# A change to a kernel

A Trainium2 kernel in Tile. Each change is traced through the code before it is run; then its result is given, and at the end why.

## The inputs

From the reference program:

~~~python
kernel_name = 'mk_seq_postln_d2_jaxref_r4_1926a8'
~~~

The reference program's inputs, by name, type and shape:

~~~text
L0_attn_x: float32 [4, 1024, 256]
L0_attn_conv_weight: float32 [256, 1, 4]
L0_attn_conv_bias: float32 [256]
L0_attn_Wr_w: float32 [256, 256]
L0_attn_Wr_b: float32 [256]
L0_attn_Wi_w: float32 [256, 256]
L0_attn_Wi_b: float32 [256]
L0_attn_log_a: float32 [256]
L0_attn_out_w: float32 [256, 256]
L0_attn_norm_w: float32 [256]
L0_ffn_W1: float32 [256, 1024]
L0_ffn_b1: float32 [1024]
L0_ffn_W2: float32 [1024, 256]
L0_ffn_b2: float32 [256]
L1_attn_in_proj_w: float32 [512, 256]
L1_attn_conv_w: float32 [256, 1, 4]
L1_attn_conv_b: float32 [256]
L1_attn_x_proj_w: float32 [33, 256]
L1_attn_dt_proj_w: float32 [256, 1]
L1_attn_dt_proj_b: float32 [256]
L1_attn_A_log: float32 [256, 16]
L1_attn_out_proj_w: float32 [256, 256]
L1_ffn_w1: float32 [256, 1024]
L1_ffn_b1: float32 [1024]
L1_ffn_w2: float32 [1024, 256]
L1_ffn_b2: float32 [256]
~~~

## The kernel

This version passes the check below. Lines that stand in the diff are not repeated here, as marked.

~~~python
from contextlib import ExitStack
import concourse.bass as bass
import concourse.tile as tile
from concourse import mybir
from concourse.masks import make_identity
from concourse._compat import with_exitstack
F32 = mybir.dt.float32
F32R = mybir.dt.float32r
AF = mybir.ActivationFunctionType
ALU = mybir.AluOpType
P = 128
D = 256
T = 512
NS = 4
INTER = 1024
# ... lines 16 to 21 stand in the diff
    tc: tile.TileContext,
    x: bass.AP,
    conv0_w: bass.AP,
    conv0_b: bass.AP,
    wrT: bass.AP,
    wr_b: bass.AP,
    wiT: bass.AP,
    wi_b: bass.AP,
    log_a: bass.AP,
    out_wT: bass.AP,
    norm_w: bass.AP,
    f0_w1: bass.AP,
    f0_b1: bass.AP,
    f0_w2: bass.AP,
    f0_b2: bass.AP,
    in_projT: bass.AP,
    conv1_w: bass.AP,
    conv1_b: bass.AP,
    x_projT: bass.AP,
    dt_w: bass.AP,
    dt_b: bass.AP,
    a_log: bass.AP,
    out_projT: bass.AP,
    f1_w1: bass.AP,
    f1_b1: bass.AP,
    f1_w2: bass.AP,
    f1_b2: bass.AP,
    out: bass.AP,
# ... lines 50 to 71 stand in the diff
    G.memset(mhalf, -0.5)
    lnhalf = ctile([P, 1], "lnhalf")
# ... lines 74 to 118 stand in the diff
    V.tensor_scalar(sp3, sp, 0.25, 1.0 / 3.0, op0=ALU.mult, op1=ALU.add)
    V.tensor_tensor(sp3, sp3, sp, ALU.mult)
    V.scalar_tensor_tensor(sp3, sp3, 0.5, sp, op0=ALU.add, op1=ALU.mult)
    V.scalar_tensor_tensor(sp3, sp3, 1.0, sp, op0=ALU.add, op1=ALU.mult)
    V.tensor_tensor(sp3, sp3, sp2, ALU.subtract)
    V.tensor_scalar(near, la, 4.0, None, op0=ALU.is_gt)
    V.tensor_tensor(sp3, sp3, near, ALU.mult)
    V.tensor_tensor(sp2, sp2, sp3, ALU.add)
    V.tensor_scalar(rate, sp2, -8.0, -1e-30, op0=ALU.mult, op1=ALU.min)
# ... lines 128 to 205 stand in the diff
        for a, b in ((0, 0), (0, 1), (1, 0)):
# ... lines 207 to 423 stand in the diff
        for n in range(NST):
# ... lines 425 to 448 stand in the diff
                        V.tensor_scalar(acc[:, s, :], pt[:, q, :], ct[:, s, n : n + 1], None, op0=ALU.mult)
# ... lines 450 to 534 stand in the diff
    import numpy as np
    g = {k: np.asarray(v) for k, v in inputs.items()}
    xp = g["L1_attn_x_proj_w"]
    nst = (xp.shape[0] - 1) // 2
    xp = np.concatenate([xp[2 * nst :], xp[: 2 * nst]], axis=0)
    return [
        ("x", g["L0_attn_x"]),
        ("conv0_w", g["L0_attn_conv_weight"][:, 0, :]),
        ("conv0_b", g["L0_attn_conv_bias"]),
        ("wrT", g["L0_attn_Wr_w"].T),
        ("wr_b", g["L0_attn_Wr_b"]),
        ("wiT", g["L0_attn_Wi_w"].T),
        ("wi_b", g["L0_attn_Wi_b"]),
        ("log_a", g["L0_attn_log_a"]),
        ("out_wT", g["L0_attn_out_w"].T),
        ("norm_w", g["L0_attn_norm_w"]),
        ("f0_w1", g["L0_ffn_W1"]),
        ("f0_b1", g["L0_ffn_b1"]),
        ("f0_w2", g["L0_ffn_W2"]),
        ("f0_b2", g["L0_ffn_b2"]),
        ("in_projT", g["L1_attn_in_proj_w"].T),
        ("conv1_w", g["L1_attn_conv_w"][:, 0, :]),
        ("conv1_b", g["L1_attn_conv_b"]),
        ("x_projT", xp.T),
        ("dt_w", g["L1_attn_dt_proj_w"][:, 0]),
        ("dt_b", g["L1_attn_dt_proj_b"]),
        ("a_log", g["L1_attn_A_log"]),
        ("out_projT", g["L1_attn_out_proj_w"].T),
        ("f1_w1", g["L1_ffn_w1"]),
        ("f1_b1", g["L1_ffn_b1"]),
        ("f1_w2", g["L1_ffn_w2"]),
        ("f1_b2", g["L1_ffn_b2"]),
    ]
def kernel(**inputs):
    import numpy as _np
    import concourse.bacc as _bacc
    import concourse.tile as _tile
    from concourse import mybir as _mybir
    from concourse.bass_utils import run_bass_kernel_spmd as _run
    nc = _bacc.Bacc("TRN2", target_bir_lowering=False, num_devices=1)
    arrays, args = {}, []
    for name, a in _layout(inputs):
        a = _np.ascontiguousarray(a)
        arrays[f"in_{name}_dram"] = a
        args.append(nc.dram_tensor(f"in_{name}_dram", a.shape, _mybir.dt.from_np(a.dtype), kind="ExternalInput").ap())
# ... lines 580 to 586 stand in the diff
~~~

## The check

Each version is built for the chip and then run in the instruction-level simulator with its race detector on. The run must end, and the outputs must be finite and agree with the reference within bounds. A version can fail by a data race, a semaphore race, a deadlock, NaN or inf, wrong values, a read of memory that it has not written, or a refusal by the build. The simulator fills memory that was never written with NaN and refuses most reads of bytes that still belong to an earlier tile. Tile gives a tile its slot at its first write; tiles of one tag take their slots in the order in which the code first writes them, while other ready work may be reordered; a deadlock over slots is found when the kernel is built.

## Change 1, to the kernel above

~~~diff
--- before.py
+++ after.py
@@ -16,6 +16,10 @@
 NI = INTER // P
 NST = 16
 LE_SET = "natural_log_exp_and_others"
+VERBOSE = False
+FIRST=[512,512]
+LAST=[512,512]
+HBUFS = 8
 @with_exitstack
 def kernel_body(
     ctx: ExitStack,
@@ -50,22 +54,38 @@
 ):
     nc = tc.nc
     NB, L, _ = x.shape
-    NHALF = L // T
-    NBLK = NB * NHALF
     cp = ctx.enter_context(tc.tile_pool(name="const", bufs=1))
     wk = ctx.enter_context(tc.tile_pool(name="work", bufs=2))
     ps = ctx.enter_context(tc.tile_pool(name="psum", bufs=2, space=bass.MemoryType.PSUM))
     dr = ctx.enter_context(tc.tile_pool(name="dram", bufs=2, space=bass.MemoryType.DRAM))
     V, S, G, TE = nc.vector, nc.scalar, nc.gpsimd, nc.tensor
+    blocks = []
+    for b in range(NB):
+        cuts = [T] * (L // T)
+        if b == 0:
+            cuts = FIRST
+        elif b == NB - 1:
+            cuts = LAST
+        t0 = 0
+        for n in cuts:
+            blocks.append((b, t0, n))
+            t0 += n
+    NBLK = len(blocks)
     def ctile(shape, name, dt=F32):
         return cp.tile(shape, dt, tag=name, name=name)
     uid = [0]
     def wtile(shape, tag, bufs, dt=F32):
         uid[0] += 1
         return wk.tile(shape, dt, tag=tag, name=f"{tag}_{uid[0]}", bufs=bufs)
-    def ptile(shape, tag="mm", bufs=4):
+    def ptile(shape, tag, bufs=2):
         uid[0] += 1
         return ps.tile(shape, F32, tag=tag, name=f"{tag}_{uid[0]}", bufs=bufs)
+    def load_x(k):
+        b, t0, n = blocks[k]
+        xn = wtile([P, NS, D], "xn", 1)
+        nc.sync.dma_start(xn[:, : n // P, :], x[b, t0 : t0 + n, :].rearrange("(s p) d -> p s d", p=P))
+        return xn
+    xn_first = load_x(0)
     ident = ctile([P, P], "ident")
     make_identity(nc, ident)
     mhalf = ctile([P, NS], "mhalf")
@@ -74,45 +94,47 @@
     G.memset(lnhalf, -0.6931471805599453)
     tiny = ctile([P, 1], "tiny")
     G.memset(tiny, 1e-18)
-    def load_vec(src, name, n=2):
+    def load_vec(src, name, n=2, q=None):
         t = ctile([P, n], name)
-        nc.sync.dma_start(t, src.rearrange("(c p) -> p c", p=P))
+        (q or nc.sync).dma_start(t, src.rearrange("(c p) -> p c", p=P))
         return t
-    def load_mat(src, name, eng=None):
+    def load_mat(src, name, q=None):
         k, m = src.shape
         t = ctile([P, k // P, m], name)
-        (eng or nc.sync).dma_start(t, src.rearrange("(c p) m -> p c m", p=P))
+        (q or nc.sync).dma_start(t, src.rearrange("(c p) m -> p c m", p=P))
         return t
+    la = load_vec(log_a, "la", q=nc.scalar)
     c0w = ctile([P, 2, 4], "c0w")
     nc.sync.dma_start(c0w, conv0_w.rearrange("(c p) k -> p c k", p=P))
     c0b = load_vec(conv0_b, "c0b")
-    la = load_vec(log_a, "la")
+    wr_sb = load_mat(wrT, "wr_sb", q=nc.scalar)
     rb = load_vec(wr_b, "rb")
     ib = load_vec(wi_b, "ib")
-    wr_sb = load_mat(wrT, "wr_sb")
     wi_sb = load_mat(wiT, "wi_sb")
     ow_sb = load_mat(out_wT, "ow_sb")
     nw = ctile([P, D], "nw")
     nc.sync.dma_start(nw, norm_w.partition_broadcast(P))
     V.tensor_scalar(rb, rb, 0.5, None, op0=ALU.mult)
     V.tensor_scalar(ib, ib, 0.5, None, op0=ALU.mult)
+    def ln_group():
+        return tc.keep_in_program_order(S.preload_act_table_set(LE_SET))
     sp = ctile([P, 2], "sp")
     sp2 = ctile([P, 2], "sp2")
     sp3 = ctile([P, 2], "sp3")
+    near = ctile([P, 2], "near")
     rate = ctile([P, 2], "rate")
     rate_h = ctile([P, 2], "rate_h")
     clip_r = ctile([P, 2], "clip_r")
     clip_s = ctile([P, 2], "clip_s")
+    S.preload_act_table_set(LE_SET)
     S.activation(sp, la, AF.Abs)
     S.activation(sp, sp, AF.Exp, scale=-1.0)
-    S.preload_act_table_set(LE_SET)
     S.activation(sp2, sp, AF.Ln, bias=1.0)
     V.tensor_scalar(sp3, sp, 1.0, -1.0, op0=ALU.add, op1=ALU.add)
     V.tensor_tensor(sp3, sp, sp3, ALU.subtract)
     V.tensor_tensor(sp2, sp2, sp3, ALU.add)
     V.tensor_scalar(sp3, la, -1.0, 0.0, op0=ALU.mult, op1=ALU.max)
     V.tensor_tensor(sp2, sp2, sp3, ALU.add)
-    near = ctile([P, 2], "near")
     V.tensor_scalar(near, sp, 1.0, None, op0=ALU.add)
     V.reciprocal(sp, near)
     V.tensor_scalar(sp, sp, -1.0, 1.0, op0=ALU.mult, op1=ALU.add)
@@ -128,78 +150,90 @@
     V.tensor_scalar(rate_h, rate, 0.5, None, op0=ALU.mult)
     V.tensor_scalar(sp3, rate, -1.0, None, op0=ALU.mult)
     V.reciprocal(sp2, sp3)
-    V.tensor_scalar(clip_r, sp2, 32.23619130191664, None, op0=ALU.mult)
+    V.tensor_scalar(clip_r, sp2, 32.23619130191664, -1.0, op0=ALU.mult, op1=ALU.add)
     V.tensor_scalar(clip_s, sp2, 160.0, None, op0=ALU.mult)
-    def split(src, name, tag):
+    def split(src, name, eng):
         k, m = src.shape
-        kc = k // P
-        hi = ctile([P, kc, m], name + "h", F32R)
-        lo = ctile([P, kc, m], name + "l", F32R)
-        for c in range(kc):
-            st = wtile([P, NI, T], "hid", 1)
-            st = st.rearrange("p a b -> p (a b)")[:, :m]
-            nc.sync.dma_start(st, src[c * P : (c + 1) * P, :])
-            G.tensor_copy(hi[:, c, :], st)
-            V.tensor_tensor(lo[:, c, :], st, hi[:, c, :].bitcast(F32), ALU.subtract)
+        hi = ctile([P, k // P, m], name + "h", F32R)
+        lo = ctile([P, k // P, m], name + "l", F32R)
+        for c in range(k // P):
+            for at in range(0, m, T):
+                st = wtile([P, T], "hid", HBUFS)
+                nc.sync.dma_start(st, src[c * P : (c + 1) * P, at : at + T])
+                h, l = hi[:, c, at : at + T], lo[:, c, at : at + T]
+                (eng.copy if eng is S else eng.tensor_copy)(h, st)
+                V.tensor_tensor(l, st, h.bitcast(F32), ALU.subtract)
         return hi, lo
+    ones = ctile([33, P], "ones", F32R)
     def bias_rows(src, name):
-        st = ctile([1, D], name + "s")
-        nc.sync.dma_start(st, src.rearrange("(o d) -> o d", o=1))
-        return st
-    W1 = [None, None]
-    W2 = [None, None]
-    B1 = [None, None]
-    B2 = [None, None]
-    def load_ffn(i, w1, b1, w2, b2):
-        W1[i] = split(w1, f"w1_{i}", "st")
-        B1[i] = load_vec(b1, f"b1_{i}", NI)
-        W2[i] = load_mat(w2, f"w2_{i}")
-        t = ctile([P, D], f"b2_{i}")
-        nc.sync.dma_start(t, b2.partition_broadcast(P))
-        B2[i] = t
-    load_ffn(0, f0_w1, f0_b1, f0_w2, f0_b2)
-    ip_hi, ip_lo = split(in_projT, "ip", "st")
-    c1w = ctile([P, 2, 4], "c1w")
-    nc.sync.dma_start(c1w, conv1_w.rearrange("(c p) k -> p c k", p=P))
-    c1b = load_vec(conv1_b, "c1b")
-    xp_w = load_mat(x_projT, "xp_w")
-    V.tensor_scalar(xp_w, xp_w, 0.5, None, op0=ALU.mult)
-    dtw = load_vec(dt_w, "dtw")
-    dtb = load_vec(dt_b, "dtb")
-    a_sb = ctile([P, 2, NST], "a_sb")
-    nc.sync.dma_start(a_sb, a_log.rearrange("(c p) n -> p c n", p=P))
-    S.activation(a_sb, a_sb, AF.Exp)
-    V.tensor_scalar(a_sb, a_sb, -1.0, None, op0=ALU.mult)
-    op_sb = load_mat(out_projT, "op_sb")
-    load_ffn(1, f1_w1, f1_b1, f1_w2, f1_b2)
+        t = ctile([33, D], name, F32R)
+        st = wtile([P, T], "c_t", 2)
+        hi = wtile([P, T], "c_e", 2, F32R)
+        G.memset(st[:33, 0:D], 0.0)
+        V.tensor_copy(t, st[:33, 0:D])
+        nc.sync.dma_start(st[0:1, 0:D], src.rearrange("(o d) -> o d", o=1))
+        nc.sync.dma_start(st[32:33, 0:D], src.rearrange("(o d) -> o d", o=1))
+        V.tensor_copy(t[0:1, :], st[0:1, 0:D])
+        V.tensor_copy(hi[32:33, 0:D], st[32:33, 0:D])
+        V.tensor_tensor(t[32:33, :], st[32:33, 0:D], hi[32:33, 0:D].bitcast(F32), ALU.subtract)
+        return t
+    W1, B1, W2, B2 = [None, None], [None, None], [None, None], [None, None]
+    IP, xp_w, dtw, dtb, a_sb, c1w, c1b, op_sb = ([None] for _ in range(8))
+    def weights_1():
+        W1[0] = split(f0_w1, "w1_0", S)
+        B1[0] = load_vec(f0_b1, "b1_0", NI)
+        W2[0] = load_mat(f0_w2, "w2_0", q=nc.scalar)
+        fill = wtile([P, T], "dtB", 1)
+        G.memset(fill[:33, :P], 1.0)
+        V.tensor_copy(ones, fill[:33, :P])
+        B2[0] = bias_rows(f0_b2, "b2_0")
+        IP[0] = split(in_projT, "ip", G)
+        c1w[0] = ctile([P, 2, 4], "c1w")
+        nc.sync.dma_start(c1w[0], conv1_w.rearrange("(c p) k -> p c k", p=P))
+        c1b[0] = load_vec(conv1_b, "c1b")
+        xp_w[0] = load_mat(x_projT, "xp_w")
+        V.tensor_scalar(xp_w[0], xp_w[0], 0.5, None, op0=ALU.mult)
+        dtw[0] = load_vec(dt_w, "dtw")
+        dtb[0] = load_vec(dt_b, "dtb")
+        a_sb[0] = ctile([P, 2, NST], "a_sb")
+        nc.sync.dma_start(a_sb[0], a_log.rearrange("(c p) n -> p c n", p=P))
+        S.activation(a_sb[0], a_sb[0], AF.Exp)
+        V.tensor_scalar(a_sb[0], a_sb[0], -1.0, None, op0=ALU.mult)
+    def weights_2():
+        op_sb[0] = load_mat(out_projT, "op_sb")
+        W1[1] = split(f1_w1, "w1_1", G)
+        B1[1] = load_vec(f1_b1, "b1_1", NI)
+        W2[1] = load_mat(f1_w2, "w2_1")
+        B2[1] = bias_rows(f1_b2, "b2_1")
     state = ctile([P, 2, NST], "state")
     carry_h = ctile([P, 2], "carry_h")
     carry_s = ctile([P, 2], "carry_s")
     halo0 = ctile([P, 2, 3], "halo0")
     halo1 = ctile([P, 2, 3], "halo1")
-    def layernorm_stats(v, mv, s):
-        st = wtile([P, 6], "bnst", 4)
+    def layernorm_stats(v, mv, s, mm):
+        st = wtile([P, 6], "bnst" + mm, 4)
         V.bn_stats(st, v[:, s, :])
         V.bn_aggr(mv[:, s, :], st)
-    def layernorm_fin(v, mv, dst):
-        nm = wtile([P, NS], "nm", 3)
-        rs = wtile([P, NS], "rs", 3)
-        G.tensor_scalar(nm, mv[:, :, 0], -1.0, None, op0=ALU.mult)
-        G.tensor_scalar(rs, mv[:, :, 1], 1e-5, None, op0=ALU.add)
-        G.tensor_tensor(rs, rs, mhalf, ALU.pow)
-        for s in range(NS):
-            G.tensor_scalar(dst[:, s, :], v[:, s, :], nm[:, s : s + 1], rs[:, s : s + 1],
-                            op0=ALU.add, op1=ALU.mult)
-    def transpose_split(src):
+    def layernorm_fin(v, mv, dst, ns, mm):
+        nm = wtile([P, NS], "nm" + mm, 2)
+        rs = wtile([P, NS], "rs" + mm, 2)
+        G.tensor_scalar(nm[:, :ns], mv[:, :ns, 0], -1.0, None, op0=ALU.mult)
+        G.tensor_scalar(rs[:, :ns], mv[:, :ns, 1], 1e-5, None, op0=ALU.add)
+        G.tensor_tensor(rs[:, :ns], rs[:, :ns], mhalf[:, :ns], ALU.pow)
+        G.tensor_tensor(nm[:, :ns], nm[:, :ns], rs[:, :ns], ALU.mult)
+        for s in range(ns):
+            S.activation(dst[:, s, :], v[:, s, :], AF.Identity, scale=rs[:, s : s + 1], bias=nm[:, s : s + 1])
+    def transpose_split(src, ns, mm):
         hi = wtile([P, 2, T], "th", 1, F32R)
         lo = wtile([P, 2, T], "tl", 1, F32R)
-        for c in range(2):
-            pt = ptile([P, T])
-            for s in range(NS):
+        n = ns * P
+        for c in range(2):
+            pt = ptile([P, T], mm)
+            for s in range(ns):
                 TE.transpose(pt[:, s * P : (s + 1) * P], src[:, s, c * P : (c + 1) * P], ident)
-            S.copy(hi[:, c, :], pt)
-            V.tensor_tensor(lo[:, c, :], pt, hi[:, c, :].bitcast(F32), ALU.subtract)
-            yield
+            S.copy(hi[:, c, :n], pt[:, :n])
+            V.tensor_tensor(lo[:, c, :n], pt[:, :n], hi[:, c, :n].bitcast(F32), ALU.subtract)
+            yield 1.2
         return hi, lo
     def mm3(dst, lhs, rhs, lsl, rsl, kc=2):
         n = 0
@@ -207,217 +241,223 @@
             for c in range(kc):
                 TE.matmul(dst, lhs[a][:, c, lsl], rhs[b][:, c, rsl], start=(n == 0), stop=(n == 3 * kc - 1))
                 n += 1
-    def ffn(i, src):
-        xt = yield from transpose_split(src)
-        hid = wtile([P, NI, T], "hid", 1)
+    def ffn(i, src, ns, mm):
+        n = ns * P
+        xt = yield from transpose_split(src, ns, mm)
+        hid = []
         for f in range(NI):
-            ph = ptile([P, T])
-            mm3(ph, W1[i], xt, slice(f * P, (f + 1) * P), slice(0, T))
-            S.activation(hid[:, f, :], ph, AF.Relu, bias=B1[i][:, f : f + 1])
-            yield
-        v = wtile([P, NS, D], "v", 2)
-        mv = wtile([P, NS, 2], "mv", 3)
-        G.tensor_tensor(v, src, B2[i].rearrange("p (o d) -> p o d", o=1).to_broadcast([P, NS, D]), ALU.add)
-        for s2 in range(NS // 2):
-            po = ptile([P, 2, D])
+            ph = ptile([P, T], mm)
+            mm3(ph[:, :n], W1[i], xt, slice(f * P, (f + 1) * P), slice(0, n))
+            h = wtile([P, T], "hid", HBUFS)
+            S.activation(h[:, :n], ph[:, :n], AF.Relu, bias=B1[i][:, f : f + 1])
+            hid.append(h)
+            yield 1.3
+        mv = wtile([P, NS, 2], "mv" + mm, 3)
+        pos = []
+        for s2 in range(ns // 2):
+            po = ptile([P, 2, D], mm)
+            TE.matmul(po, ones, B2[i].rearrange("p (o d) -> p o d", o=1).to_broadcast([33, 2, D]),
+                      start=True, stop=False)
+            pos.append(po)
+        for f in range(NI):
+            for s in range(ns):
+                TE.matmul(pos[s // 2][:, s % 2, :], hid[f][:, s * P : (s + 1) * P], W2[i][:, f, :],
+                          start=False, stop=(s % 2 == 1 and f == NI - 1))
+            yield 0.43 * ns
+        for s2 in range(ns // 2):
+            sl = src[:, 2 * s2 : 2 * s2 + 2, :]
+            V.tensor_tensor(sl, pos[s2], sl, ALU.add)
             for q in range(2):
-                s = 2 * s2 + q
-                for f in range(NI):
-                    TE.matmul(po[:, q, :], hid[:, f, s * P : (s + 1) * P], W2[i][:, f, :],
-                              start=(f == 0), stop=(f == NI - 1))
-                yield
-            V.tensor_tensor(v[:, 2 * s2 : 2 * s2 + 2, :], po, v[:, 2 * s2 : 2 * s2 + 2, :], ALU.add)
-            for q in range(2):
-                layernorm_stats(v, mv, 2 * s2 + q)
-            yield
-        return v, mv
-    def stage_a(k):
-        b, half = divmod(k, NHALF)
-        xn = wtile([P, NS, D], "xn", 1)
-        nc.sync.dma_start(xn, x[b, half * T : (half + 1) * T, :].rearrange("(s p) d -> p s d", p=P))
+                layernorm_stats(src, mv, 2 * s2 + q, mm)
+            yield 1.4
+        return src, mv
+    def conv(dst, src, w, bias, n):
+        V.tensor_scalar(dst, src[:, 0:n], w[:, 0:1], bias, op0=ALU.mult, op1=ALU.add)
+        for t in range(1, 4):
+            V.scalar_tensor_tensor(dst, src[:, t : t + n], w[:, t : t + 1], dst, op0=ALU.mult, op1=ALU.add)
+    def with_halo(tag, src, halo, c, n, first, last):
+        t = wtile([P, T + 3], f"{tag}{c}", 1)
+        if first:
+            G.memset(t[:, 0:3], 0.0)
+        else:
+            G.tensor_copy(t[:, 0:3], halo[:, c, :])
+        S.copy(t[:, 3 : n + 3], src)
+        if not last:
+            G.tensor_copy(halo[:, c, :], t[:, n : n + 3])
+        return t
+    def stage_a(k, xn=None):
+        mm = "mm2"
+        b, t0, n = blocks[k]
+        ns, first, last = n // P, t0 == 0, t0 + n == L
+        if xn is None:
+            xn = load_x(k)
         xcs = []
         for c in range(2):
-            pt = ptile([P, T])
-            for s in range(NS):
+            pt = ptile([P, T], mm)
+            for s in range(ns):
                 TE.transpose(pt[:, s * P : (s + 1) * P], xn[:, s, c * P : (c + 1) * P], ident)
-            xt = wtile([P, T + 3], f"xt{c}", 1)
-            if half == 0:
-                G.memset(xt[:, 0:3], 0.0)
-            else:
-                G.tensor_copy(xt[:, 0:3], halo0[:, c, :])
-            S.copy(xt[:, 3 : T + 3], pt)
-            if half < NHALF - 1:
-                G.tensor_copy(halo0[:, c, :], xt[:, T : T + 3])
-            xc = wtile([P, T], f"xc{c}", 1)
-            V.tensor_scalar(xc, xt[:, 0:T], c0w[:, c, 0:1], c0b[:, c : c + 1], op0=ALU.mult, op1=ALU.add)
-            for t in range(1, 4):
-                V.scalar_tensor_tensor(xc, xt[:, t : t + T], c0w[:, c, t : t + 1], xc, op0=ALU.mult, op1=ALU.add)
+            xt = with_halo("xt", pt[:, :n], halo0, c, n, first, last)
+            xc = wtile([P, T], f"xc{c}", 1)[:, :n]
+            conv(xc, xt, c0w[:, c, :], c0b[:, c : c + 1], n)
             xcs.append(xc)
-            yield
+            yield 2.1
         rr, ee, tis = [], [], []
         for c in range(2):
-            pr = ptile([P, T])
-            for ci in range(2):
-                TE.matmul(pr, wr_sb[:, ci, c * P : (c + 1) * P], xcs[ci], start=(ci == 0), stop=(ci == 1))
-            thr = wtile([P, T], "a_thr", 2)
-            S.activation(thr, pr, AF.Tanh, scale=0.5, bias=rb[:, c : c + 1])
-            rr.append(thr)
-            yield
-            pi = ptile([P, T])
-            for ci in range(2):
-                TE.matmul(pi, wi_sb[:, ci, c * P : (c + 1) * P], xcs[ci], start=(ci == 0), stop=(ci == 1))
-            thi = wtile([P, T], "a_thi", 2)
-            S.activation(thi, pi, AF.Tanh, scale=0.5, bias=ib[:, c : c + 1])
-            tis.append(thi)
-            yield
-        for c in range(2):
-            e = wtile([P, T], "a_e", 2)
+            for w, bias, tag, lst in ((wr_sb, rb, "a_thr", rr), (wi_sb, ib, "a_thi", tis)):
+                pr = ptile([P, T], mm)[:, :n]
+                for ci in range(2):
+                    TE.matmul(pr, w[:, ci, c * P : (c + 1) * P], xcs[ci], start=(ci == 0), stop=(ci == 1))
+                th = wtile([P, T + 1], tag, 2)[:, :n]
+                S.activation(th, pr, AF.Tanh, scale=0.5, bias=bias[:, c : c + 1])
+                lst.append(th)
+                yield 1.7
+        for c in range(2):
+            e = wtile([P, T], "a_e", 2)[:, :n]
             S.activation(e, rr[c], AF.Exp, scale=rate[:, c : c + 1], bias=rate[:, c : c + 1])
             S.activation(e, e, AF.Relu, scale=-1.0, bias=1.0)
-            G.tensor_scalar(rr[c], rr[c], 1.0, clip_r[:, c : c + 1], op0=ALU.add, op1=ALU.min)
+            V.tensor_scalar(rr[c], rr[c], clip_r[:, c : c + 1], 1.0, op0=ALU.min, op1=ALU.add)
             V.scalar_tensor_tensor(xcs[c], tis[c], 1.0, xcs[c], op0=ALU.add, op1=ALU.mult)
             ee.append(e)
-            yield
-        bb = xcs
-        S.preload_act_table_set(LE_SET)
-        for c in range(2):
-            S.activation(ee[c], ee[c], AF.Ln, bias=tiny)
-        hs = []
-        for c in range(2):
-            S.activation(ee[c], ee[c], AF.Exp, scale=0.5, bias=lnhalf)
-            V.scalar_tensor_tensor(bb[c], ee[c], 5e-4, bb[c], op0=ALU.max, op1=ALU.mult)
-            cum = wtile([P, T + 1], f"cum{c}", 1)
-            if half == 0:
+            if c == 0:
+                yield 1.0
+        pl = ln_group()
+        with tc.issue_after(pl.ins):
+            for c in range(2):
+                S.activation(ee[c], ee[c], AF.Ln, bias=tiny)
+            for c in range(2):
+                S.activation(ee[c], ee[c], AF.Exp, scale=0.5, bias=lnhalf)
+        yield 3.5
+        for c in range(2):
+            V.scalar_tensor_tensor(xcs[c], ee[c], 5e-4, xcs[c], op0=ALU.max, op1=ALU.mult)
+            cum = wtile([P, T + 1], "a_thi", 2)
+            if first:
                 G.memset(cum[:, 0:1], 0.0)
             else:
                 G.tensor_copy(cum[:, 0:1], carry_s[:, c : c + 1])
-            V.tensor_tensor_scan(cum[:, 1 : T + 1], rr[c], clip_s[:, c : c + 1].to_broadcast([P, T]),
+            V.tensor_tensor_scan(cum[:, 1 : n + 1], rr[c], clip_s[:, c : c + 1].to_broadcast([P, n]),
                                  cum[:, 0:1], op0=ALU.add, op1=ALU.min)
-            yield
-            G.tensor_tensor(rr[c], cum[:, 1 : T + 1], cum[:, 0:T], ALU.subtract)
+            yield 1.2
+            G.tensor_tensor(rr[c], cum[:, 1 : n + 1], cum[:, 0:n], ALU.subtract)
             S.activation(rr[c], rr[c], AF.Exp, scale=rate_h[:, c : c + 1])
-            h = wtile([P, T], f"h{c}", 1)
-            V.tensor_tensor_scan(h, rr[c], bb[c],
-                                 0.0 if half == 0 else carry_h[:, c : c + 1], op0=ALU.mult, op1=ALU.add)
-            if half < NHALF - 1:
-                G.tensor_copy(carry_s[:, c : c + 1], cum[:, T : T + 1])
-                G.tensor_copy(carry_h[:, c : c + 1], h[:, T - 1 : T])
-            hs.append(h)
-            yield
-        v = wtile([P, NS, D], "v", 2)
-        mv = wtile([P, NS, 2], "mv", 3)
+            V.tensor_tensor_scan(xcs[c], rr[c], xcs[c],
+                                 0.0 if first else carry_h[:, c : c + 1], op0=ALU.mult, op1=ALU.add)
+            if not last:
+                G.tensor_copy(carry_s[:, c : c + 1], cum[:, n : n + 1])
+                G.tensor_copy(carry_h[:, c : c + 1], xcs[c][:, n - 1 : n])
+            yield 1.2
+        v = wtile([P, NS, D], "y1", 2)
+        mv = wtile([P, NS, 2], "mv" + mm, 3)
         ms = wtile([P, NS], "ms", 2)
-        pos = []
-        for s2 in range(NS // 2):
-            po = ptile([P, 2, D])
+        for s2 in range(ns // 2):
+            po = ptile([P, 2, D], mm)
+            mq = ms[:, 2 * s2 : 2 * s2 + 2]
             for q in range(2):
                 s = 2 * s2 + q
                 for c in range(2):
-                    TE.matmul(po[:, q, :], hs[c][:, s * P : (s + 1) * P], ow_sb[:, c, :],
+                    TE.matmul(po[:, q, :], xcs[c][:, s * P : (s + 1) * P], ow_sb[:, c, :],
                               start=(c == 0), stop=(c == 1))
                 S.activation(v[:, s, :], po[:, q, :], AF.Square, accum_out=ms[:, s : s + 1])
-            pos.append(po)
-            yield
-        G.tensor_scalar(ms, ms, 1.0 / D, 1e-6, op0=ALU.mult, op1=ALU.add)
-        G.tensor_tensor(ms, ms, mhalf, ALU.pow)
-        for s in range(NS):
-            V.scalar_tensor_tensor(v[:, s, :], pos[s // 2][:, s % 2, :], ms[:, s : s + 1], nw,
-                                   op0=ALU.mult, op1=ALU.mult)
-            G.tensor_tensor(v[:, s, :], v[:, s, :], xn[:, s, :], ALU.add)
-            layernorm_stats(v, mv, s)
-        yield
-        y = wtile([P, NS, D], "y1", 1)
-        layernorm_fin(v, mv, y)
-        yield
-        return y
+            G.tensor_scalar(mq, mq, 1.0 / D, 1e-6, op0=ALU.mult, op1=ALU.add)
+            G.tensor_tensor(mq, mq, mhalf[:, 0:2], ALU.pow)
+            for q in range(2):
+                s = 2 * s2 + q
+                V.scalar_tensor_tensor(v[:, s, :], po[:, q, :], ms[:, s : s + 1], nw,
+                                       op0=ALU.mult, op1=ALU.mult)
+                G.tensor_tensor(v[:, s, :], v[:, s, :], xn[:, s, :], ALU.add)
+                layernorm_stats(v, mv, s, mm)
+            yield 2.0
+        layernorm_fin(v, mv, v, ns, mm)
+        yield 1.5
+        return v
     def stage_b(k, y):
-        v, mv = yield from ffn(0, y)
-        x2 = wtile([P, NS, D], "x2", 2)
-        layernorm_fin(v, mv, x2)
-        yield
+        mm = "mm1"
+        ns = blocks[k][2] // P
+        v, mv = yield from ffn(0, y, ns, mm)
+        x2 = wtile([P, NS, D], "x2", 3)
+        layernorm_fin(v, mv, x2, ns, mm)
+        yield 1.5
         return x2
     def stage_c(k, x2):
-        b, half = divmod(k, NHALF)
-        hi, lo = yield from transpose_split(x2)
+        mm = "mm1"
+        b, t0, n = blocks[k]
+        ns, first, last = n // P, t0 == 0, t0 + n == L
+        xt = yield from transpose_split(x2, ns, mm)
         xss = []
         for c in range(2):
-            pi = ptile([P, T])
-            mm3(pi, (ip_hi, ip_lo), (hi, lo), slice(c * P, (c + 1) * P), slice(0, T))
-            xi = wtile([P, T + 3], f"xt{c}", 1)
-            if half == 0:
-                G.memset(xi[:, 0:3], 0.0)
-            else:
-                G.tensor_copy(xi[:, 0:3], halo1[:, c, :])
-            S.copy(xi[:, 3 : T + 3], pi)
-            if half < NHALF - 1:
-                G.tensor_copy(halo1[:, c, :], xi[:, T : T + 3])
-            xs = wtile([P, T], f"u{c}", 2)
-            th = wtile([P, T], "c_t", 2)
-            V.tensor_scalar(xs, xi[:, 0:T], c1w[:, c, 0:1], c1b[:, c : c + 1], op0=ALU.mult, op1=ALU.add)
-            for t in range(1, 4):
-                V.scalar_tensor_tensor(xs, xi[:, t : t + T], c1w[:, c, t : t + 1], xs, op0=ALU.mult, op1=ALU.add)
+            pi = ptile([P, T], mm)[:, :n]
+            mm3(pi, IP[0], xt, slice(c * P, (c + 1) * P), slice(0, n))
+            xi = with_halo("xi", pi, halo1, c, n, first, last)
+            xs = wtile([P, T], f"u{c}", 2)[:, :n]
+            th = wtile([P, T], "c_t", 2)[:, :n]
+            conv(xs, xi, c1w[0][:, c, :], c1b[0][:, c : c + 1], n)
             S.activation(th, xs, AF.Tanh, scale=0.5)
             V.scalar_tensor_tensor(xs, th, 1.0, xs, op0=ALU.add, op1=ALU.mult)
             xss.append(xs)
-            yield
-        g2 = wtile([P, NS, D], "g2", 1)
-        for s2 in range(NS // 2):
-            pz = ptile([P, 2, D])
+            yield 2.8
+        g2 = wtile([P, NS, D], "g2", 2)
+        for s2 in range(ns // 2):
+            pz = ptile([P, 2, D], mm)
             for q in range(2):
                 s = 2 * s2 + q
-                mm3(pz[:, q, :], (hi, lo), (ip_hi, ip_lo), slice(s * P, (s + 1) * P), slice(D, 2 * D))
+                mm3(pz[:, q, :], xt, IP[0], slice(s * P, (s + 1) * P), slice(D, 2 * D))
             zs = g2[:, 2 * s2 : 2 * s2 + 2, :]
             S.activation(zs, pz, AF.Tanh, scale=0.5)
             V.scalar_tensor_tensor(zs, zs, 1.0, pz, op0=ALU.add, op1=ALU.mult)
-            yield
-        px = ptile([P, T])
-        for c in range(2):
-            TE.matmul(px[:33, :], xp_w[:, c, :], xss[c], start=(c == 0), stop=(c == 1))
-        xp = wtile([33, T], "c_e", 2)
-        S.copy(xp, px[:33, :])
+            yield 1.3
+        px = ptile([P, T], mm)[:33, :n]
+        for c in range(2):
+            TE.matmul(px, xp_w[0][:, c, :], xss[c], start=(c == 0), stop=(c == 1))
+        xp = wtile([33, T], "c_e", 2)[:, :n]
+        S.copy(xp, px)
         xd = dr.tile([17, T], F32, tag="xd", name=f"xd_{k}", bufs=2)
-        nc.sync.dma_start(xd, xp[0:17, :])
-        dtB = wtile([P, T], "dtB", 1)
-        nc.sync.dma_start(dtB, xd[0].partition_broadcast(P))
-        pc = ptile([P, NS, 33])
-        for s in range(NS):
+        nc.sync.dma_start(xd[:, :n], xp[0:17, :])
+        dtB = wtile([P, T], "dtB", 1)[:, :n]
+        nc.sync.dma_start(dtB, xd[0, :n].partition_broadcast(P))
+        pc = ptile([P, NS, 33], mm)
+        for s in range(ns):
             TE.transpose(pc[:, s, :], xp[:, s * P : (s + 1) * P], ident[:33, :33])
         ct = wtile([P, NS, NST], "ct", 2)
-        V.tensor_scalar(ct, pc[:, :, 17:33], 0.25, None, op0=ALU.mult)
-        yield
-        us, dts, dl = [], [], []
-        for c in range(2):
-            pre = wtile([P, T], f"dt{c}", 2)
-            G.tensor_scalar(pre, dtB, dtw[:, c : c + 1], dtb[:, c : c + 1], op0=ALU.mult, op1=ALU.add)
-            e = wtile([P, T], "c_e", 2)
+        V.tensor_scalar(ct[:, :ns, :], pc[:, :ns, 17:33], 0.25, None, op0=ALU.mult)
+        yield 1.7
+        dts, es = [], []
+        for c in range(2):
+            pre = wtile([P, T], f"dt{c}", 2)[:, :n]
+            G.tensor_scalar(pre, dtB, dtw[0][:, c : c + 1], dtb[0][:, c : c + 1], op0=ALU.mult, op1=ALU.add)
+            e = wtile([P, T], "c_e", 2)[:, :n]
             S.activation(e, pre, AF.Abs)
             S.activation(e, e, AF.Exp, scale=-1.0)
-            dl.append((pre, e))
-        yield
-        S.preload_act_table_set(LE_SET)
-        for c in range(2):
-            pre, e = dl[c]
-            t = wtile([P, T], "c_t", 2)
-            S.activation(t, e, AF.Ln, bias=1.0)
-            w = wtile([P, T], "dtB", 1)
-            G.tensor_scalar(w, e, 1.0, -1.0, op0=ALU.add, op1=ALU.add)
-            G.tensor_tensor(w, e, w, ALU.subtract)
-            V.tensor_tensor(t, t, w, ALU.add)
+            dts.append(pre)
+            es.append(e)
+            if c == 0:
+                yield 1.5
+        pl = ln_group()
+        ts = []
+        with tc.issue_after(pl.ins):
+            for c in range(2):
+                t = wtile([P, T], "c_t", 2)[:, :n]
+                S.activation(t, es[c], AF.Ln, bias=1.0)
+                ts.append(t)
+        yield 2.5
+        for c in range(2):
+            pre, e, t = dts[c], es[c], ts[c]
+            w = wtile([P, T], "dtB", 1)[:, :n]
+            G.tensor_scalar(w, e, 1.0, 1.0, op0=ALU.mult, op1=ALU.add)
+            V.scalar_tensor_tensor(w, w, -1.0, e, op0=ALU.add, op1=ALU.subtract)
+            G.tensor_tensor(t, t, w, ALU.subtract)
             V.tensor_tensor(t, t, e, ALU.min)
             V.scalar_tensor_tensor(pre, pre, 0.0, t, op0=ALU.max, op1=ALU.add)
             V.tensor_tensor(xss[c], pre, xss[c], ALU.mult)
-            us.append(xss[c])
-            dts.append(pre)
-            yield
-        return xd, us, dts, ct, g2
+            yield 2.4
+        return xd, xss, dts, ct, g2
     def stage_s(k, pre):
-        half = k % NHALF
+        b, t0, n_ = blocks[k]
+        ns, first, last = n_ // P, t0 == 0, t0 + n_ == L
         xd, us, dts, ct, g2 = pre
         acc = wtile([P, NS, D], "acc", 1)
         bbs = {}
         def load_b(n):
-            bb = wtile([P, T], "Bb", 4)
-            nc.sync.dma_start(bb, xd[1 + n].partition_broadcast(P))
+            bb = wtile([P, T], "Bb", 4)[:, :n_]
+            nc.sync.dma_start(bb, xd[1 + n, :n_].partition_broadcast(P))
             bbs[n] = bb
         for n in range(3):
             load_b(n)
@@ -425,24 +465,25 @@
             if n + 3 < NST:
                 load_b(n + 3)
             bb = bbs[n]
-            hs = []
+            hs = wtile([P, 2, T], "hs", 2)
             for c in range(2):
-                pa = ptile([P, T], "dA", 2)
-                S.activation(pa, dts[c], AF.Exp, scale=a_sb[:, c, n : n + 1])
-                db = wtile([P, T], "dB", 3)
+                pa = ptile([P, T], "dA")[:, :n_]
+                S.activation(pa, dts[c], AF.Exp, scale=a_sb[0][:, c, n : n + 1])
+                db = wtile([P, T], "dB", 3)[:, :n_]
                 G.tensor_tensor(db, us[c], bb, ALU.mult)
-                h = wtile([P, T], "hs", 4)
-                V.tensor_tensor_scan(h, pa, db, 0.0 if half == 0 else state[:, c, n : n + 1],
+                V.tensor_tensor_scan(hs[:, c, :n_], pa, db, 0.0 if first else state[:, c, n : n + 1],
                                      op0=ALU.mult, op1=ALU.add)
-                if half < NHALF - 1:
-                    G.tensor_copy(state[:, c, n : n + 1], h[:, T - 1 : T])
-                hs.append(h)
-            for s2 in range(NS // 2):
-                pt = ptile([P, 2, D], "hT", 2)
+                if c == 0:
+                    yield
+            if not last:
+                V.tensor_copy(state[:, :, n : n + 1], hs[:, :, n_ - 1 : n_])
+            yield
+            for s2 in range(ns // 2):
+                pt = ptile([P, 2, D], "hT")
                 for q in range(2):
                     s = 2 * s2 + q
                     for c in range(2):
-                        TE.transpose(pt[:, q, c * P : (c + 1) * P], hs[c][:, s * P : (s + 1) * P], ident)
+                        TE.transpose(pt[:, q, c * P : (c + 1) * P], hs[:, c, s * P : (s + 1) * P], ident)
                 for q in range(2):
                     s = 2 * s2 + q
                     if n == 0:
@@ -450,85 +491,106 @@
                     else:
                         V.scalar_tensor_tensor(acc[:, s, :], pt[:, q, :], ct[:, s, n : n + 1], acc[:, s, :],
                                                op0=ALU.mult, op1=ALU.add)
-            yield
+                yield
         return acc, g2
-    def stage_d(k, acc, g2, x2):
-        b, half = divmod(k, NHALF)
-        G.tensor_tensor(g2, acc, g2, ALU.mult)
+    def stage_d1(k, acc, g2, x2):
+        mm = "mm2"
+        ns = blocks[k][2] // P
+        G.tensor_tensor(g2[:, :ns, :], acc[:, :ns, :], g2[:, :ns, :], ALU.mult)
         ygs = []
         for c in range(2):
-            pt = ptile([P, T])
-            for s in range(NS):
+            pt = ptile([P, T], mm)
+            for s in range(ns):
                 TE.transpose(pt[:, s * P : (s + 1) * P], g2[:, s, c * P : (c + 1) * P], ident)
-            yg = wtile([P, T], "c_t", 2)
-            S.copy(yg, pt)
+            yg = wtile([P, T + 1], "a_thr", 2)[:, : ns * P]
+            S.copy(yg, pt[:, : ns * P])
             ygs.append(yg)
-            yield
-        v = wtile([P, NS, D], "v", 2)
-        mv = wtile([P, NS, 2], "mv", 3)
-        for s2 in range(NS // 2):
-            po = ptile([P, 2, D])
+            yield 1.5
+        v = wtile([P, NS, D], "x3", 1)
+        mv = wtile([P, NS, 2], "mv" + mm, 3)
+        for s2 in range(ns // 2):
+            po = ptile([P, 2, D], mm)
             for q in range(2):
                 s = 2 * s2 + q
                 for c in range(2):
-                    TE.matmul(po[:, q, :], ygs[c][:, s * P : (s + 1) * P], op_sb[:, c, :],
+                    TE.matmul(po[:, q, :], ygs[c][:, s * P : (s + 1) * P], op_sb[0][:, c, :],
                               start=(c == 0), stop=(c == 1))
             V.tensor_tensor(v[:, 2 * s2 : 2 * s2 + 2, :], po, x2[:, 2 * s2 : 2 * s2 + 2, :], ALU.add)
             for q in range(2):
-                layernorm_stats(v, mv, 2 * s2 + q)
-            yield
-        x3 = wtile([P, NS, D], "x3", 1)
-        layernorm_fin(v, mv, x3)
-        yield
-        v, mv = yield from ffn(1, x3)
-        layernorm_fin(v, mv, v)
-        nc.sync.dma_start(out[b, half * T : (half + 1) * T, :].rearrange("(s p) d -> p s d", p=P), v)
-        yield
-    ys, x2s, pres, accs = {}, {}, {}, {}
-    def run_a(k):
-        ys[k] = yield from stage_a(k)
-    def run_bc(k):
+                layernorm_stats(v, mv, 2 * s2 + q, mm)
+            yield 2.0
+        layernorm_fin(v, mv, v, ns, mm)
+        yield 1.5
+        return v
+    def stage_d2(k, x3):
+        mm = "mm2"
+        b, t0, n = blocks[k]
+        v, mv = yield from ffn(1, x3, n // P, mm)
+        layernorm_fin(v, mv, v, n // P, mm)
+        nc.sync.dma_start(out[b, t0 : t0 + n, :].rearrange("(s p) d -> p s d", p=P), v[:, : n // P, :])
+        yield 1.5
+    ys, x2s, pres, accs, x3s = {}, {}, {}, {}, {}
+    def run_a(k, xn=None):
+        ys[k] = yield from stage_a(k, xn)
+    def run_b(k):
         x2s[k] = yield from stage_b(k, ys.pop(k))
+    def run_c(k):
         pres[k] = yield from stage_c(k, x2s[k])
     def run_s(k):
         accs[k] = yield from stage_s(k, pres.pop(k))
-    def run_d(k):
+    def run_d1(k):
         acc, g2 = accs.pop(k)
-        yield from stage_d(k, acc, g2, x2s.pop(k))
+        x3s[k] = yield from stage_d1(k, acc, g2, x2s.pop(k))
+    def run_d2(k):
+        yield from stage_d2(k, x3s.pop(k))
     def chain(*gens):
         for g in gens:
             yield from g
-    def weave(main, streams):
-        n_main = NST
+    def weave(main, n_main, streams):
         done = [0.0] * len(streams)
         live = [True] * len(streams)
         for i, _ in enumerate(main):
             for j, (g, n) in enumerate(streams):
                 while live[j] and done[j] < n * (i + 1) / n_main:
-                    try:
-                        next(g)
-                        done[j] += 1
-                    except StopIteration:
+                    w = next(g, -1.0)
+                    if w is not None and w < 0:
                         live[j] = False
+                    else:
+                        done[j] += 1.0 if w is None else w
         for j, (g, _) in enumerate(streams):
-            for _ in g:
-                pass
-    N_STEPS = 64
-    for _ in chain(run_a(0), run_bc(0)):
+            for w in g:
+                done[j] += 1.0 if w is None else w
+        if VERBOSE:
+            print("weights", done)
+    WA, WB, WC, WD = 24.0, 31.0, 21.0, 40.0
+    for _ in run_a(0, xn_first):
         pass
-    if NBLK > 1:
-        for _ in run_a(1):
-            pass
+    weights_1()
+    for _ in chain(run_b(0), run_c(0), run_a(1)):
+        pass
+    weights_2()
     for j in range(NBLK):
-        rest = []
+        s1, s2, w1, w2 = [], [], 0.0, 0.0
+        f = [blocks[i][2] / T if i < NBLK else 0.0 for i in range(j + 4)]
+        if j == 0:
+            s1.append(run_b(1))
+            s2.append(run_a(2))
+            w1 += WB * f[1]
+            w2 += WA * f[2]
+        if j + 1 < NBLK:
+            s1.append(run_c(j + 1))
+            w1 += WC * f[j + 1]
+        if j + 2 < NBLK:
+            s1.append(run_b(j + 2))
+            w1 += WB * f[j + 2]
         if j > 0:
-            rest.append(run_d(j - 1))
-        if j + 1 < NBLK:
-            rest.append(run_bc(j + 1))
-        if j + 2 < NBLK:
-            rest.append(run_a(j + 2))
-        weave(run_s(j), [(chain(*rest), N_STEPS)])
-    for _ in run_d(NBLK - 1):
+            s2 += [run_d1(j - 1), run_d2(j - 1)]
+            w2 += WD * f[j - 1]
+        if j + 3 < NBLK:
+            s2.append(run_a(j + 3))
+            w2 += WA * f[j + 3]
+        weave(run_s(j), NST * (2 + blocks[j][2] // P // 2), [(chain(*s1), w1), (chain(*s2), w2)])
+    for _ in chain(run_d1(NBLK - 1), run_d2(NBLK - 1)):
         pass
 _OUTS = [((4, 1024, 256), "float32")]
 def _layout(inputs):
@@ -580,7 +642,7 @@
     for i, (shape, dtype) in enumerate(_OUTS):
         dt = _mybir.dt.from_np(_np.dtype(dtype))
         args.append(nc.dram_tensor(f"out_{i}_dram", shape, dt, kind="ExternalOutput").ap())
-    with _tile.TileContext(nc) as tc:
+    with _tile.TileContext(nc, schedule_with_timeline_sim=True) as tc:
         kernel_body(tc, *args)
     r = _run(nc, [arrays], core_ids=[0])
     return r.results[0]["out_0_dram"]
~~~

### Trace

1. Hunks in order.
 - Constants: `HBUFS = 8`, FIRST/LAST both [512,512].
 - `blocks` replaces the half arithmetic. `ptile` now needs a tag with bufs 2 (mm1, mm2, dA, hT). `load_x` is added.
 - Loads move to other queues. `near` moves and `clip_r` gains -1.
 - `split` stages through [P,T] tiles of tag "hid". `ones` and `bias_rows` are new F32R const tiles.
 - Layernorm finish moves to ScalarE. `ffn` uses eight [P,T] "hid" tiles, a bias matmul and both `po` tiles at once.
 - Stage A reuses a_thi. Stage C gets its own xi tag. Stage S gets `hs` [P,2,T]. Stage D is split into d1 and d2.
 - `weave` takes two streams with weights.

2. PSUM space. mm1, mm2, dA and hT with 2 tiles each of 2 KiB make 8 banks, exactly the eight that the Trainium skill's PSUM page gives.

3. SBUF space, in bytes per partition with 32-byte padding.
 - Const: ident 512, wr/wi/ow/op 8192, nw 1024, ones 512, w1 32768, w2 16384, b2 2048, ip 8192, small tiles 1376. Total 71008.
 - Work: hid 16384, xn 4096, xt 4160, xi 4160, xc 4096, a_thr 4160, a_thi 4160, a_e 4096, y1 8192, x2 12288, th and tl 8192, u 8192, c_t 4096, c_e 4096, g2 8192, dtB 2048, dt 8192, acc 4096, Bb 8192, dB 6144, hs 8192, x3 4096, small 1280. Total 140800.
 - The sum is 211808. The SBUF page's 224 − 16 KiB leaves about 212,800, so about 1,000 bytes remain. It fits, narrowly.

4. Is every row of the bias matmul written? `V.tensor_copy(t, st[:33, 0:D])` zeroes rows 0–32, then rows 0 and 32 get the rounded value and its remainder. `ones` is written from `fill[:33, :P]` before the first run_b. Operands of the row-32 subtract all start at partition 32. K = 33 on both operands. Closed by those writes.

5. Is the accumulation flag sound? The bias matmul with `start=True` covers all 512 columns of each `po`, and later matmuls have `start=False`. One bank is cleared and set once, so both halves accumulate on the bias. Sound.

6. `clip_r`: min(th, clip−1)+1 equals min(th+1, clip). In stage A, `cum` takes a_thi after both thi have been read in the first c loop. Values unchanged.

7. Lifetimes across the weave.
 - g2 (2 bufs): c(j+1) first writes its g2 at stream weight 8.0 of 52, about 15 %; d1(j−1) emits its last transposes of the old one at 1.5, about 2–4 %. It is free in code order.
 - acc: d1(j−1) reads it in the first weave step, and stage S writes acc only in the third. Closed.
 - x2 (3 bufs): the oldest is read by d1(j−1) early in the weave, while b(j+2) writes last. Closed.
 - y1 (2 bufs): at weave j ≥ 1 only y(j+2) and y(j+3) live. At j = 0, a(2) ends at 25.8/48 and run_b(2) begins at 52/83, so the `ys.pop(2)` key exists.

8. Tag "hid" is shared by b (stream 1, mm1) and d2 (stream 2, mm2). Each `ffn` writes eight `hid` tiles before its first releasing matmul. Can the two interleave while 8 slots hold fewer than both sets?
 Weave weights: d2's hid f is emitted when stream 2's done is 8.5 + 2.4 + 1.3f = 10.9 + 1.3f. For b after c: 21.1 + 2.4 + 1.3f = 23.5 + 1.3f. With n = 512, n_main = 16·4 = 64.

9. A middle trip, j = 4: w1 = 52, w2 = 40 + 24 = 64. Targets per step are 0.8125 and 1.0. d2's hid 7 (20.0) comes at step 20 or 21; b's hid 0 (23.5) at step 29. All eight of d2's are written first, and b's wait only on d2's second phase. No cycle. j = 0 has no d2, and j = 6 has no b (j+2 = 8).

10. The trip j = 5: NB·2 = 8 blocks, so j+3 = 8 is outside and `s2.append(run_a(j + 3))` is skipped. w2 = 40 and the step target is 0.625; b(7) still exists, so w1 = 52 and the target is 0.8125.
 - d2(4): hid 5 at 17.4 → step 28; hid 6 at 18.7 → step 30; hid 7 at 20.0 → step 32 or 33.
 - b(7): hid 0 at 23.5 → step 29; hid 1 at 24.8 → step 31.
 First-write order of the tag: d0 d1 d2 d3 d4 d5, b0, d6, b1, d7. Eight slots are full after d6.

11. Can any of the eight be released so b1, then d7, gets a slot?
 - b0 is read only by b's second phase, which follows b1…b7 and needs `po` in mm1 after ph7. Not available.
 - d0 is read by `TE.matmul(pos[s // 2][:, s % 2, :], hid[f]...` for s = 0..3, hence needs pos[0] and pos[1]. mm2 has two slots. ph7 of d2 occupies one, and its only reader is the Relu that writes d7. pos[0] takes the other slot, and pos[1] must wait for ph7.
 So d7 waits for a hid slot, the slot waits for d0's matmuls with s = 2,3, those wait for pos[1], which waits for ph7, which waits for d7. The circle is closed.

12. Could reordering escape? Tiles of one tag are first written in code order, so b0 cannot be moved behind d7; moving d7 ahead of b1 would still find no free slot. Stage S and the tail use no "hid". The cycle therefore stands on every schedule.

13. Remaining places. `split` staging frees each "hid" tile after its copy and subtract, before any weave. c_e has three tiles in two slots per stage C, but xp's readers (the xd store and the transposes) need no later c_e tile. `hs` state copy reads column 511 of both c after both scans. None adds a fault.

14. Weighing: steps 2 to 7 and 13 close. The slot cycle in weave j = 5 over "hid" and mm2 is certain, and it is met while the kernel is built. The forecast is a deadlock.

Verdict before the run: it deadlocks (chance of passing: 5 in 100).

### Result

The version deadlocked.

~~~text
DeadlockException: Deadlock detected!
Tile hid_1585_6628 (needed by I-6629, InstActivation from kernel.py::252) is waiting for a slot of tag 'hid' of pool 'work' (bufs=8); all of that tag's slots are held by hid_1538_6438, hid_1542_6461, hid_1551_6490, hid_1556_6520, hid_1567_6551, hid_1572_6581, hid_1578_6598, hid_1582_6612.
Tile mm1_1597_6668 (needed by I-6669, InstMatmult from kernel.py::242) is waiting for a slot of tag 'mm1' of pool 'psum' (bufs=2); all of that tag's slots are held by mm1_1584_6621, mm1_1591_6645.
Tile mm2_1602_6687 (needed by I-6688, InstMatmult from kernel.py::259) is waiting for a slot of tag 'mm2' of pool 'psum' (bufs=2); all of that tag's slots are held by mm2_1593_6654, mm2_1601_6685.
If the tiles on a line above must be live at the same time, raise bufs= for their tag or give some of them another tag.
  line 645, in kernel: with _tile.TileContext(nc, schedule_with_timeline_sim=True) as tc:
~~~

## Trying a fix

Steps 10 to 12 found it: `hid_1585_6628` is likely b(7)'s second hidden tile (its `ph` is `mm1_1584_6621`), `mm2_1593_6654` is d2(4)'s last `ph`, and `mm2_1601_6685` and `mm2_1602_6687` are its `po` pair. The repair must restore weave 4's pace in weave 5.

~~~diff
--- before.py
+++ after.py
@@ -590,4 +590,6 @@
             s2.append(run_a(j + 3))
             w2 += WA * f[j + 3]
+        elif j + 2 < NBLK:
+            w2 += WA * f[j + 2]
         weave(run_s(j), NST * (2 + blocks[j][2] // P // 2), [(chain(*s1), w1), (chain(*s2), w2)])
     for _ in chain(run_d1(NBLK - 1), run_d2(NBLK - 1)):
~~~

Only weave 5 changes: w2 becomes 64, so stream 2 advances 1.0 a step. d2(4)'s last hidden tile comes by step 21, b(7)'s first at step 29, as in weave 4. Tile b0 then waits only for d2's second phase, which has both mm2 slots. No tile is added, so the roughly 1,000 spare bytes stay. Weaves 6 and 7 hold no second user of the tag. The remaining risk is a value or build fault that the deadlock hid. Chance of passing: 88 in 100.

The patched version passed the check.

The run confirms that weave 5 was the only weave that deadlocked, and that the change's values and build pass the check; the patched version was not run on a chip. It cures the fault by emission order and undoes no line. Weave 4's pace is more than the repair must restore: it is enough that d2(4)'s last hidden tile is written before b(7)'s first. Stream 2 now ends at step 40 of 64, so d2(4) no longer spreads over stage S's last 24 steps. The streams still share eight `hid` slots, and separate tags would need 16384 bytes where about 1,000 are spare.

## Why change 1 failed

The deciding rule is the check's: tiles of one tag are first written in code order. That order gives b0 one of the eight slots before d7 is written, and none of the eight is freed until d7 has been written. The kernel before the change was protected by its structure: one `hid` tile held a whole `ffn`, and one stream ran beside stage S, so no two `ffn` calls interleaved.

On a chip. The build stops while the instructions are being ordered, so no program exists and nothing reaches a chip.

The trace in hindsight. Steps 10 and 11 decided it: the full tag after d6, and the circle through `pos[1]`, ph7 and d7.

Step 10 is false in "b0, d6, b1, d7". The third tile of b needs 26.1/0.8125 = 32.1, so step 33, where stream 1 runs first. In exact arithmetic d7 at 20.0 needs more than 32 steps of 0.625, also step 33. The order is b1, b2, d7, and `mm1_1591` numbered before `mm2_1593` agrees. The cycle is unaffected.

Step 12 is false in saying that the tail uses no "hid": the last `run_d2` calls `ffn`, which writes eight `hid` tiles. They come after the stuck weave in code order, so the cycle stands. The "first c loop" of step 6 is the third loop over `c` in stage A, the one with `ee.append(e)`; it still comes before `cum`.

The recounted byte total, 211808, stands. The deadlock stopped the build before any value was computed. The patched version, which alters only a weight in weave 5, passed, so the values and the accumulation flag of steps 4 to 6 hold in the check.

To carry over. When two interleaved streams share a slot tag, each must hold several of its tiles before freeing any, and together they need more than its slots, work out the emission order for every trip, above all the late trips where one stream loses a stage and its pace drops.
